# A change to a kernel

A Trainium2 kernel in raw Bass. Each change is traced through the code before it is run; then its result is given, and at the end why.

## The inputs

From the reference program:

~~~python
kernel_name = 'mk_prb_d1_jaxref_r4_42e5b3'
~~~

The reference program's inputs, by name, type and shape:

~~~text
L0_attn_x: float32 [8, 512, 256]
L0_attn_in_proj_w: float32 [512, 256]
L0_attn_in_proj_b: float32 [512]
L0_attn_conv_w: float32 [256, 1, 4]
L0_attn_conv_b: float32 [256]
L0_attn_bc_w: float32 [32, 256]
L0_attn_bc_b: float32 [32]
L0_attn_dt_w: float32 [256, 256]
L0_attn_dt_b: float32 [256]
L0_attn_A_log: float32 [256, 16]
L0_attn_D: float32 [256]
L0_attn_out_w: float32 [256, 256]
L0_attn_out_b: float32 [256]
L0_attn_ln_g: float32 [256]
L0_attn_ln_b: float32 [256]
L0_ffn_rw1: float32 [256, 256]
L0_ffn_rb1: float32 [256]
L0_ffn_rw2: float32 [256, 8]
L0_ffn_rb2: float32 [8]
L0_ffn_we1: float32 [8, 256, 1024]
L0_ffn_be1: float32 [8, 1024]
L0_ffn_we2: float32 [8, 1024, 256]
L0_ffn_be2: float32 [8, 256]
~~~

## The kernel

This version passes the check below. Parts that the changes do not touch are left out, as marked.

~~~python
from contextlib import ExitStack
import concourse.bass as bass
from concourse import mybir
from concourse.alu_op_type import AluOpType as ALU
ACT = mybir.ActivationFunctionType
AX = mybir.AxisListType
F32 = mybir.dt.float32
BF16 = mybir.dt.bfloat16
I32 = mybir.dt.int32
P = 128
B, L, D = 8, 512, 256
KD = D // P
NST, TAPS = 16, 4
E, H, TOPK = 8, 1024, 2
KH = H // P
TOK = B * L
TT = TOK // P
TB = L // P
EPS = 1e-5
MT = TOPK * TOK // P + E - 1
STEPS = 9
assert STEPS * B - 1 == MT
MC = MT + 3
PARTS = 96
BW = H + D
WBUF = 3
RING = 4
DECAYS = 4
# ... lines 29 to 31 left out
C_INB, C_CW, C_CB, C_DTB, C_D, C_AL, C_RB1, C_BCB, NCOL = 0, 4, 12, 14, 16, 18, 50, 52, 53
NBC = 2 * NST
W_IN, W_BC, W_DT, W_OUT, NW = 0, 512, 544, 800, 1056
# ... lines 35 to 37 left out
def build(nc, x, cols, rows, wmix, wroute, brows, we1, we2, consts, constb, out):
    ctx = ExitStack()
    with ctx:
        def sb(name, shape, dt=F32):
            return ctx.enter_context(nc.sbuf_tensor(name, shape, dt))
        def sem(name):
            return ctx.enter_context(nc.semaphore(name))
# ... lines 45 to 56 left out
        col = sb("col", [P, NCOL])
# ... lines 58 to 63 left out
        gid = sb("gid", [P, MC], I32)
# ... lines 65 to 69 left out
        ring = sb("ring", [P, RING, KD, L])
        da = sb("da", [P, DECAYS, KD, L])
        xx = sb("xx", [P, 2, KD, L])
        xnt, xc = xx[:, 0, :, :], xx[:, 1, :, :]
        gd = sb("gd", [P, 2, KD, L])
        gs, dtt = gd[:, 0, :, :], gd[:, 1, :, :]
        xs = sb("xs", [P, KD, L + TAPS - 1])
        sp = sb("sp", [P, KD, L])
        bcs = sp[0:NBC, 1, :]
        y = sb("y", [P, KD, L])
# ... lines 80 to 82 left out
        rep = sb("rep", [P, REPS, 2, L])
# ... lines 84 to 93 left out
        def rsqrt_part(dve, n, res, var, ti, tf, done, c):
            if n > 0:
                dve.wait_ge(done, c + n)
            if n == 0:
                dve.tensor_scalar(var, var, EPS, None, ALU.add).then_inc(done, 1)
            elif n == 1:
                dve.tensor_single_scalar(ti, var.bitcast(I32), 1, ALU.logical_shift_right).then_inc(done, 1)
            elif n == 2:
                dve.tensor_scalar(res.bitcast(I32), ti, -1.0, float(0x5F3759DF), ALU.mult, ALU.add).then_inc(done, 1)
            elif n % 3 == 0:
                dve.tensor_tensor(tf, res, res, ALU.mult).then_inc(done, 1)
            elif n % 3 == 1:
                dve.scalar_tensor_tensor(tf, tf, -0.5, var, ALU.mult, ALU.mult).then_inc(done, 1)
            else:
                dve.scalar_tensor_tensor(res, tf, 1.5, res, ALU.add, ALU.mult).then_inc(done, 1)
# ... lines 109 to 114 left out
        s_w1 = [sem(f"s_w1_{q}") for q in range(WBUF)]
# ... lines 116 to 118 left out
        xnb = [da[:, q, :, :].rearrange("p k (j f) -> p (k j) f", j=2) for q in range(2)]
# ... lines 120 to 130 left out
        xtb = [xnt, xc]
# ... lines 132 to 139 left out
        nslot_big = w1s[:, WBUF - 1, 0, 0:E * MC]
# ... lines 141 to 147 left out
        s_xn_stored = [sem(f"s_xn_stored{q}") for q in range(2)]
# ... lines 149 to 167 left out
        with nc.Block() as block:
            @block.sync
            def _(sync):
# ... lines 171 to 175 left out
                def store(h, q):
                    sync.wait_ge(s_xn, h * 8 + 4 * q + 4)
                    sync.dma_start(xn_v[h * 2 + q], xnb[q]).then_inc(s_xn_stored[q], 16)
# ... lines 179 to 184 left out
            def _(pool):
                for r in range(3):
                    pool.dma_start(spare[32 * r:32 * r + 32, :], brows).then_inc(s_bias_in, 16)
                for i in range(0, B // 2):
                    for q in range(2):
                        n = i * 2 + q
                        xa = xall[:, bass.ts(n, TB), :]
# ... lines 192 to 194 left out
                        pool.tensor_tensor(xa, xa, xnb[q], ALU.add).then_inc(s_residual, 1)
# ... lines 196 to 200 left out
                def link(ins):
                    n[0] += 1
                    ins.then_inc(s_bias_step, 1)
                    pool.wait_ge(s_bias_step, n[0])
                for r in range(3):
                    rows_e = stage1[32 * r:32 * r + E, :]
                    link(pool.tensor_tensor(rows_e, rows_e, rowb[32 * r:32 * r + E, 0:D], ALU.add))
# ... lines 208 to 216 left out
            def _(dve):
# ... lines 218 to 224 left out
                def invert(g):
                    first, last = groups[g]
                    at = slice(first * TB, (last + 1) * TB)
                    dve.wait_ge(s_meanvar, (last + 1) * TB)
                    rsqrt(dve, rstd1[:, at], mv1[:, at, 1], ti1[:, at], tf1[:, at], s_rsqrt, g * RSQ)
                def norm(h, q):
                    if h > 0:
                        dve.wait_ge(s_xn_stored[q], h * 16)
                        dve.wait_ge(s_turned, (h * 2 + q) * 2 - 2)
                        dve.wait_ge(s_residual, h * 2 + q - 1)
                    for j in range(TB):
                        t = (h * 2 + q) * TB + j
                        dve.tensor_scalar(xnb[q][:, j, :], xall[:, t, :], mv1[:, t, 0:1], rstd1[:, t:t + 1],
                                          ALU.subtract, ALU.mult).then_inc(s_xn, 1)
# ... lines 239 to 295 left out
            def _(act):
                act.dma_start(ident[:, :], consts[:, K_ID:K_ID + P]).then_inc(s_const, 16)
                act.dma_start(wr, wroute).then_inc(s_const, 16)
                act.dma_start(col[:, :], cols).then_inc(s_const, 16)
# ... lines 300 to 302 left out
                def copy_xt(h, q):
                    act.wait_ge(s_xt_stored[q], h * 16)
                    for k in range(KD):
                        act.wait_ge(s_turned, h * 4 + 2 * q + k + 1)
                        act.activation(xtb[q][:, k, :], psum[f"up{k}"][:, :], ACT.Copy).then_inc(s_xt_copied, 1)
                def hidden(h, q):
                    for m in range(KD):
                        act.wait_ge(s_route_mm, h * 4 + 2 * q + m + 1)
                        act.activation(rv[q][:, m, :], psum[f"tr{m}"][:, :], ACT.Silu,
                                       bias=col[:, C_RB1 + m:C_RB1 + m + 1]).then_inc(s_route_hidden, 1)
                def copy_logits(h, q):
                    act.wait_ge(s_logits_mm, h * 2 + q + 1)
                    act.activation(logit[:, bass.ts(h * 2 + q, TB), :],
                                   psum["yx"][:, 0:TB * E].rearrange("p (j e) -> p j e", e=E),
                                   ACT.Copy).then_inc(s_logits, 1)
                act.wait_ge(s_const, 48)
                act.activation(scrap[:, 0:1], col[:, 0:1], ACT.Silu).then_inc(s_logits, 1)
                copy_xt(0, 0)
                copy_xt(0, 1)
                hidden(0, 0)
# ... lines 323 to 326 left out
                for i in range(0, B // 2 - 1):
                    copy_xt(i + 1, 0)
                    hidden(i, 1)
                    copy_logits(i, 0)
                    copy_xt(i + 1, 1)
                    hidden(i + 1, 0)
                    copy_logits(i, 1)
                hidden(B // 2 - 1, 1)
# ... lines 335 to 340 left out
        k_iota, k_j = ks[:, K_IOTA - P:K_J - P], ks[:, K_J - P:K_128 - P]
        k_128, k_rst = ks[:, K_128 - P:K_RST - P], ks[:, K_RST - P:K_TOK - P]
        k_tok, k_pad = ks[:, K_TOK - P:K_PAD - P], ks[:, K_PAD - P:NK - P]
        both = th[:, P:2 * P].bitcast(BF16)
        KT = TOPK * TT
        pv = th[:, 256:1024].rearrange("p (n c) -> p n c", c=KT)
        slotf, af, bf, idv, wv, l01, e2 = (pv[:, i, :] for i in range(7))
        sloti, ai, bi = (pv[:, i, :].bitcast(I32) for i in range(7, 10))
        em = pv[:, 10, :]
        cnt, nt, sinc, st = em[:, 0:8], em[:, 8:16], em[:, 16:24], em[:, 24:32]
        st128, unit = em[:, 32:40], em[:, 40:48]
# ... lines 352 to 361 stand in the diff
        s_counts = sem("s_counts")
        s_values = sem("s_values")
        s_pos_onehot = sem("s_pos_onehot")
        s_ids_in = sem("s_ids_in")
# ... lines 366 to 372 stand in the diff
        s_sum = sem("s_sum")
        s_scanned = sem("s_scanned")
        s_a = sem("s_a")
        s_pad = sem("s_pad")
        s_xnt = sem("s_xnt")
        s_xtok = sem("s_xtok")
        s_fr_ready = sem("s_fr_ready")
        s_fr_read = sem("s_fr_read")
        s_tap0 = sem("s_tap0")
        s_taps = sem("s_taps")
# ... lines 383 to 386 left out
        s_conv = sem("s_conv")
# ... lines 388 to 407 left out
        s_hidden = sem("s_hidden")
        s_down_ready = sem("s_down_ready")
        s_weighed = sem("s_weighed")
        s_scattered = sem("s_scattered")
        CT = KD * (TAPS - 1)
        IN = 8
# ... lines 414 to 425 stand in the diff
        front = {use: n for n, use in enumerate(uses)}
        def positive(n):
            return not isinstance(n, int) or n > 0
        with nc.Block() as block:
            @block.sync
            def _(sync):
                def load_xnt(b):
                    sync.wait_ge(s_fr_ready, front["gate", b - 1, 1] + 1)
# ... lines 434 to 446 left out
                def load_w1(b, i):
                    j, q = b * STEPS + i, i % WBUF
                    e = sync.value_load(te_i[0:1, bass.ds(j, 1)], min_val=0, max_val=E - 1)
                    if positive(b) or i >= WBUF:
                        sync.wait_ge(s_up_ready, j * 2 - 2 * WBUF + 2)
                    sync.dma_start(w1s[:, q, :, :],
                                   we1[bass.ds(e, 1)].rearrange("o (k p) h -> p (o k) h", p=P)).then_inc(s_w1[q], 16)
                def store_bc(b):
                    if b == 0:
                        sync.wait_ge(s_first_read, 1)
                    else:
                        sync.wait_ge(s_fr_read, front["bc", b, 0] + 1)
# ... lines 459 to 468 left out
                for i in range(WBUF):
                    load_w1(0, i)
                store_bc(0)
                sync.wait_ge(s_tables, 2)
                for g in range(REPS):
                    load_rep(g)
                sync.dma_start(xtok[:, :, :], xn_v[0]).then_inc(s_xtok, 16)
                for b in range(B):
# ... lines 477 to 488 stand in the diff
                            load_xtok(b)
# ... lines 490 to 496 stand in the diff
                                            bass.IndirectOffsetOnAxis(ap=gid[:, j:j + 1], axis=0)).then_inc(s_gathered[j % 2], 16)
                def scatter(s, b, i):
                    if s > 0:
                        pool.wait_ge(s_scattered, s * 16)
                    if i == 5:
                        pool.wait_ge(s_out_rows, (b + B) * 16)
                    pool.wait_ge(s_weighed, s + 1)
                    pool.indirect_dma_start(out[:, :], bass.IndirectOffsetOnAxis(ap=sid[:, s:s + 1], axis=0), yo[:, :], None,
                                            bounds_check=TOK - 1, oob_is_err=False,
                                            compute_op=ALU.add).then_inc(s_scattered, 16)
                def add_state(b, i, r):
# ... lines 508 to 513 left out
                    pool.tensor_tensor(y[:, :, :], y[:, :, :], ring[:, g % RING, :, :],
                                       ALU.add).then_inc(s_sum, 1)
                def gated(b):
                    pool.wait_ge(s_sum, (b + 1) * NST)
                    pool.wait_ge(s_fr_read, front["gate", b, 1] + 1)
                    pool.tensor_tensor(y[:, :, :], y[:, :, :], gs[:, :, :], ALU.mult).then_inc(s_y_gated, 1)
                def add_eps(b):
                    var = mv[:, :, 1]
                    pool.wait_ge(s_ln_meanvar, (b + 1) * TB)
                    pool.tensor_scalar(var, var, EPS, None, ALU.add).then_inc(s_ln_eps, 1)
                def newton(b):
                    pool.wait_ge(s_ln_seed, b + 1)
                    pool.wait_ge(s_ln_eps, b + 1)
                    pool.tensor_tensor(rt_t[:, :], rstd[:, :], rstd[:, :], ALU.mult).then_inc(s_ln_newton, 1)
                    pool.wait_ge(s_ln_newton, b * 6 + 1)
                    pool.tensor_tensor(rt_t[:, :], rt_t[:, :], mv[:, :, 1], ALU.mult).then_inc(s_ln_newton, 1)
                    pool.wait_ge(s_ln_newton, b * 6 + 2)
                    pool.tensor_scalar(rt_t[:, :], rt_t[:, :], -0.5, 1.5, ALU.mult, ALU.add).then_inc(s_ln_newton, 1)
                    pool.wait_ge(s_ln_newton, b * 6 + 3)
                    pool.tensor_tensor(rstd[:, :], rt_t[:, :], rstd[:, :], ALU.mult).then_inc(s_ln_newton, 1)
                    pool.wait_ge(s_ln_newton, b * 6 + 4)
                    pool.tensor_tensor(rt_t[:, :], mv[:, :, 0], rstd[:, :], ALU.mult).then_inc(s_ln_newton, 1)
                    pool.wait_ge(s_ln_newton, b * 6 + 5)
                    pool.tensor_scalar(rt_t[:, :], rt_t[:, :], -1.0, None, ALU.mult).then_inc(s_ln_newton, 1)
                def finish(b):
                    pool.wait_ge(s_ln_normed, (b + 1) * TB)
                    pool.tensor_tensor(xtok[:, :, :], xtok[:, :, :],
                                       gam[:, :].unsqueeze(1).to_broadcast([P, TB, D]), ALU.mult).then_inc(s_ln_scaled, 1)
                def add_out(b, tiles, scaled):
                    pool.wait_ge(s_scattered, tiles * 16)
                    pool.wait_ge(s_ln_scaled, scaled)
                    pool.dma_start(out_v[b], xtok[:, :, :], accum_op=ALU.add).then_inc(s_out_rows, 16)
                def step(b, i, prev=None, last=False):
                    s = b * STEPS + i
                    if s + 3 < MT:
# ... lines 549 to 551 left out
                    if not (last and i == STEPS - 1):
                        scatter(s, b, i)
                    if i == 2 and prev is not None:
                        add_eps(prev)
                    if i == 3 and prev is not None:
                        newton(prev)
                    if i < IN and not (last and i == IN - 1):
                        add_state(b, i, 1)
                    if i == IN - 1 and not last:
                        gated(b)
# ... lines 562 to 580 stand in the diff
                    for i in range(STEPS):
                        step(b, i, prev=b - 1 if b > 0 else None, last=b == B - 1)
                pool.wait_ge(s_scattered, MT * 16)
                for half in range(2):
                    pool.wait_ge(s_last_scaled[half], 2)
                    pool.dma_start(out_v[B - 1][:, 2 * half:2 * half + 2, :], xtok[:, 2 * half:2 * half + 2, :],
                                   accum_op=ALU.add).then_inc(s_out_rows, 16)
                for q in range(2):
                    pool.wait_ge(s_gathered[q], 16 * ((MT + 1 - q) // 2))
                pool.wait_ge(s_scattered, 16 * MT)
                pool.wait_ge(s_out_rows, 16 * (2 * B + 1))
            @block.scalar
            def _(act):
                act.activation(aneg, aneg, ACT.Exp).then_inc(s_a, 1)
                def conv_in(b, m, f):
# ... lines 596 to 598 left out
                    act.activation(xsv[:, m, :], psum["fr"][:, :], ACT.Identity,
                                   bias=col[:, C_INB + m:C_INB + m + 1]).then_inc(s_fr_read, 1)
# ... lines 601 to 605 left out
                    w = C_CW + TAPS * m
                    act.activation(xc[:, m, :], xs[:, m, 0:L], ACT.Identity, scale=col[:, w:w + 1],
                                   bias=col[:, C_CB + m:C_CB + m + 1]).then_inc(s_tap0, 1)
                def gate_in(b, m, f):
                    if positive(b) and m == 0:
                        act.wait_ge(s_y_gated, b)
                    act.wait_ge(s_fr_ready, f + 1)
                    act.activation(gs[:, m, :], psum["fr"][:, :], ACT.Silu,
                                   bias=col[:, C_INB + KD + m:C_INB + KD + m + 1]).then_inc(s_fr_read, 1)
                def conv_act(b):
                    act.wait_ge(s_taps, (b + 1) * CT)
                    for m in range(KD):
                        act.activation(xc[:, m, :], xc[:, m, :], ACT.Silu).then_inc(s_conv, 1)
                def first_bc():
                    act.wait_ge(s_first_mm, 1)
                    act.wait_ge(s_link, 1)
                    act.wait_ge(s_bias_step, 3)
                    act.activation(bcs, psum[FIRST[0]][0:NBC, :], ACT.Identity,
                                   bias=col[0:NBC, C_BCB:C_BCB + 1]).then_inc(s_first_read, 1)
                def first_dt(m):
# ... lines 626 to 628 left out
                    act.activation(sp[:, m, :], psum[FIRST[m + 1]][:, :], ACT.Abs,
                                   bias=col[:, C_DTB + m:C_DTB + m + 1]).then_inc(s_softplus, 1)
                    act.activation(xsv[:, m, :], psum[FIRST[m + 1]][:, :], ACT.Identity,
                                   bias=col[:, C_DTB + m:C_DTB + m + 1]).then_inc(s_first_read, 1)
                def bc_in(b, f):
                    act.wait_ge(s_fr_ready, f + 1)
                    act.wait_ge(s_dt, b)
                    act.activation(bcs, psum["fr"][0:NBC, :], ACT.Identity,
                                   bias=col[0:NBC, C_BCB:C_BCB + 1]).then_inc(s_fr_read, 1)
                def dt_in(b, m, f):
# ... lines 639 to 641 left out
                    act.activation(sp[:, m, :], psum["fr"][:, :], ACT.Abs,
                                   bias=col[:, C_DTB + m:C_DTB + m + 1]).then_inc(s_softplus, 1)
                    act.activation(xsv[:, m, :], psum["fr"][:, :], ACT.Identity,
                                   bias=col[:, C_DTB + m:C_DTB + m + 1]).then_inc(s_fr_read, 1)
                def exp_dt(b):
                    act.wait_ge(s_softplus, b * 4 + 2)
                    act.activation(sp[:, :, :], sp[:, :, :], ACT.Exp, scale=-1.0).then_inc(s_softplus, 1)
# ... lines 649 to 651 left out
                def start_sum(b):
                    if b > 0:
                        act.wait_ge(s_fr_ready, front["out", b - 1, 1] + 1)
                    else:
                        act.wait_ge(s_tables, 2)
                    act.wait_ge(s_conv, (b + 1) * KD)
                    for m in range(KD):
                        act.activation(y[:, m, :], xc[:, m, :], ACT.Copy, scale=col[:, C_D + m:C_D + m + 1]).then_inc(s_y_start, 1)
                def decay(b, i, r):
# ... lines 661 to 664 left out
                    for k in range(KD):
                        n = i * NU + r
                        act.activation(da[:, g % DECAYS, k, 1:], dtt[:, k, 1:], ACT.Exp,
                                       scale=aneg[:, k, n:n + 1]).then_inc(s_decay, 1)
                def copy_x(j):
                    act.wait_ge(s_x_turned, j + 1)
# ... lines 671 to 686 stand in the diff
                    if n >= 4:
                        act.wait_ge(s_table, n - 3)
                    act.activation(scrap[:, n % 4:n % 4 + 1], col[:, 0:1], func).then_inc(s_table, 1)
                    tables[0] += 1
                def hidden(j, h):
                    act.wait_ge(s_up_ready, j * 2 + h + 1)
                    if h == 0 and j >= HBUF:
                        act.wait_ge(s_down_ready, j - HBUF + 1)
                    act.activation(ht[:, j % HBUF, 4 * h:4 * h + 4, :],
                                   psum[f"up{h}"][:, :].rearrange("p (k c) -> p k c", c=P),
                                   ACT.Silu).then_inc(s_hidden, 1)
                def weigh(j):
# ... lines 699 to 701 left out
                    act.activation(yo[:, :], yx_y, ACT.Copy, scale=wslot[:, bass.ds(j, 1)]).then_inc(s_weighed, 1)
# ... lines 703 to 705 left out
                def seed_exp(b):
                    act.wait_ge(s_ln_log, b + 1)
                    act.activation(rstd[:, :], rt_l[:, :], ACT.Exp, scale=-0.5).then_inc(s_ln_seed, 1)
                def normalise(b):
                    act.wait_ge(s_ln_newton, b * 6 + 6)
                    for j in range(TB):
                        act.activation(xtok[:, j, :], xtok[:, j, :], ACT.Identity, scale=rstd[:, j:j + 1],
                                       bias=rt_t[:, j:j + 1]).then_inc(s_ln_normed, 1)
                def step(b, i):
                    s = b * STEPS + i
                    prepare = b < B - 1
                    if i + 1 < IN and s > 0:
                        decay(b, i + 1, 0)
                    if i == 7 and prepare:
                        ln_dt(b + 1)
                    if s + 1 < MT:
# ... lines 722 to 728 stand in the diff
                    if i in (2, 3) and prepare:
                        conv_in(b + 1, i - 2, front["in", b + 1, i - 2])
                    if i == 4 and prepare:
                        conv_act(b + 1)
                    if i == 5 and prepare:
                        bc_in(b + 1, front["bc", b + 1, 0])
                        dt_in(b + 1, 0, front["dt", b + 1, 0])
                    if i == 6 and prepare:
                        dt_in(b + 1, 1, front["dt", b + 1, 1])
                    if i == 3 and b > 0:
                        seed_root(b - 1)
                    table_of(ACT.Exp)
                    if i == 3 and b > 0:
                        seed_exp(b - 1)
                    if s + 2 < MT:
                        copy_x(s + 2)
                    if i + 1 < IN:
                        decay(b, i + 1, 1)
                    if i == 8 and prepare:
                        for r in range(NU):
                            decay(b + 1, 0, r)
                    if s < MT:
                        weigh(s)
                    if i == 4 and b > 0:
# ... lines 753 to 784 stand in the diff
                act.wait_ge(s_ln_rsqrt, RSQ)
                for j in (0, 1):
                    act.wait_ge(s_last_centred, j + 1)
                    act.activation(xtok[:, j, :], xtok[:, j, :], ACT.Copy, scale=rstd[:, j:j + 1]).then_inc(s_last_scaled[0], 1)
            @block.vector
            def _(dve):
                dve.memset(xs[:, :, 0:TAPS - 1], 0.0).then_inc(s_pad, 1)
                dve.wait_ge(s_a, 1)
                dve.tensor_scalar(aneg, aneg, -1.0, None, ALU.mult).then_inc(s_a, 1)
                dve.wait_ge(s_pad, 1)
                def tap(b, m, t):
                    if t == 1:
                        dve.wait_ge(s_tap0, b * KD + m + 1)
                    else:
                        dve.wait_ge(s_taps, b * CT + (TAPS - 1) * m + t - 1)
                    w = C_CW + TAPS * m + t
                    dve.scalar_tensor_tensor(xc[:, m, :], xs[:, m, t:t + L], col[:, w:w + 1], xc[:, m, :],
                                             ALU.mult, ALU.add).then_inc(s_taps, 1)
                def inputs(b):
# ... lines 804 to 806 left out
                    dve.scalar_tensor_tensor(dtt[:, :, :], xsv, 0.0, sp[:, :, :], ALU.max, ALU.add).then_inc(s_dt, 1)
                    dve.wait_ge(s_dt, b + 1)
                    dve.wait_ge(s_conv, (b + 1) * KD)
                    dve.tensor_tensor(u[:, :, :], xc, dtt[:, :, :], ALU.mult).then_inc(s_dtx, 1)
                def times_b(g):
# ... lines 812 to 816 left out
                    dve.tensor_tensor(drive[:, :, :], u[:, :, :],
                                      rep[:, g % REPS, 0:1, :].to_broadcast([P, KD, L]), ALU.mult).then_inc(s_times_b, 1)
                def scan(g):
# ... lines 820 to 822 left out
                    dve.tensor_tensor_scan(states, da[:, g % DECAYS, :, :].rearrange("p k l -> p (k l)"), states, 0.0,
                                           ALU.mult, ALU.add).then_inc(s_scanned, 1)
                def times_c(g):
# ... lines 826 to 828 left out
                    dve.tensor_tensor(ring[:, g % RING, :, :], drive[:, :, :],
                                      rep[:, g % REPS, 1:2, :].to_broadcast([P, KD, L]), ALU.mult).then_inc(s_times_c, 1)
                def gated(b):
                    dve.wait_ge(s_sum, (b + 1) * NST)
                    dve.wait_ge(s_fr_read, front["gate", b, 1] + 1)
                    dve.tensor_tensor(y[:, :, :], y[:, :, :], gs[:, :, :], ALU.mult).then_inc(s_y_gated, 1)
                def add_xn(b, half):
                    if half == 0:
                        dve.wait_ge(s_xtok, b * 16 + 16)
                    dve.wait_ge(s_fr_ready, front["out", b, half] + 1)
                    two = xtok[:, 2 * half:2 * half + 2, :]
                    dve.tensor_tensor(two, two, psum["fr"][:, :].rearrange("p (j d) -> p j d", j=2), ALU.add).then_inc(s_fr_read, 1)
                def statistics(b, j):
                    if j % 2 == 0:
                        dve.wait_ge(s_fr_read, front["out", b, j // 2] + 1)
# ... lines 844 to 856 left out
                def between(b, i, k):
# ... lines 858 to 866 left out
                    if i in (2, 3) and k >= 5 and b < B - 1:
                        tap(b + 1, i - 2, k - 4)
# ... lines 869 to 879 left out
                def link(ins):
                    steps[0] += 1
                    ins.then_inc(s_link, 1)
# ... lines 883 to 885 left out
                link(dve.tensor_tensor(lg, logit.rearrange("p t e -> p e t"),
                                       rowb[:, D:D + E].unsqueeze(2).to_broadcast([P, E, TT]), ALU.add))
                index = k_iota[:, 0:E].unsqueeze(2).to_broadcast([P, E, TT])
                def largest(of, top, k):
                    best = af[:, k * TT:(k + 1) * TT]
                    link(dve.tensor_reduce(best, of.rearrange("p e t -> p t e"), AX.X, ALU.max))
                    link(dve.tensor_tensor(beats, of, best.unsqueeze(1).to_broadcast([P, E, TT]), ALU.is_equal))
                    link(dve.scalar_tensor_tensor(tmp, index, -float(E), beats, ALU.add, ALU.mult))
                    link(dve.tensor_reduce(bf[:, 0:TT], tmp.rearrange("p e t -> p t e"), AX.X, ALU.min))
                    link(dve.scalar_tensor_tensor(top, index, -float(E),
                                                  bf[:, 0:TT].unsqueeze(1).to_broadcast([P, E, TT]), ALU.add, ALU.is_equal))
                largest(lg, top0, 0)
                link(dve.scalar_tensor_tensor(rank, top0, -3.0e38, lg, ALU.mult, ALU.add))
                largest(rank, top1, 1)
                dve.tensor_tensor(both.rearrange("p (e t) -> p e t", e=E), top0, top1, ALU.add).then_inc(s_both, 1)
                dve.tensor_tensor(l01[:, 0:TT], af[:, TT:2 * TT], af[:, 0:TT], ALU.subtract).then_inc(s_diff, 1)
                dve.wait_ge(s_counts, 2)
                tot = psum["totals"][:, 0:256]
                link(dve.tensor_tensor_scan(incl.rearrange("p e t -> p (e t)"), k_rst, tot, 0.0, ALU.mult, ALU.add))
                link(dve.tensor_tensor(slot, incl, tot.rearrange("p (e t) -> p e t", e=E), ALU.subtract))
                link(dve.tensor_copy(cnt, incl[:, :, TT - 1]))
                link(dve.tensor_tensor(tmp, cnt.unsqueeze(2).to_broadcast([P, E, TT]),
                                       k_128.unsqueeze(1).to_broadcast([P, E, TT]), ALU.is_gt))
                link(dve.tensor_reduce(nt, tmp, AX.X, ALU.add))
                link(dve.memset(unit, 1.0))
                link(dve.tensor_tensor_scan(sinc, unit, nt, 0.0, ALU.mult, ALU.add))
                link(dve.tensor_tensor(st, sinc, nt, ALU.subtract))
                link(dve.tensor_scalar(st128, st, float(P), None, ALU.mult))
                link(dve.tensor_tensor(slot, slot, psum["before"][:, 0:256].rearrange("p (e t) -> p e t", e=E), ALU.add))
                link(dve.tensor_tensor(slot, slot, st128.unsqueeze(2).to_broadcast([P, E, TT]), ALU.add))
                for k, top in enumerate((top0, top1)):
                    link(dve.tensor_tensor(tmp, top, slot, ALU.mult))
                    link(dve.tensor_reduce(slotf[:, k * TT:(k + 1) * TT], tmp.rearrange("p e t -> p t e"), AX.X, ALU.add))
# ... lines 919 to 921 left out
                link(dve.tensor_copy(af, ai))
                link(dve.tensor_copy(bf, bi))
                link(dve.tensor_tensor(idv.rearrange("p (k t) -> p k t", k=TOPK),
                                       k_tok.unsqueeze(1).to_broadcast([P, TOPK, TT]),
                                       bf.rearrange("p (k t) -> p k t", k=TOPK), ALU.subtract))
                dve.wait_ge(s_exp2, 1)
                link(dve.tensor_scalar(l01[:, TT:2 * TT], e2[:, 0:TT], 1.0, None, ALU.add))
                link(dve.reciprocal(wv[:, 0:TT], l01[:, TT:2 * TT]))
                dve.tensor_tensor(wv[:, TT:2 * TT], e2[:, 0:TT], wv[:, 0:TT], ALU.mult).then_inc(s_values, 1)
# ... lines 931 to 966 stand in the diff
                    inputs(b)
                    for i in range(IN):
                        step(b, i)
                for g in (B * NST - 2, B * NST - 1):
                    dve.wait_ge(s_times_c, g + 1)
                    dve.wait_ge(s_sum, g)
                    dve.tensor_tensor(y[:, :, :], y[:, :, :], ring[:, g % RING, :, :], ALU.add).then_inc(s_sum, 1)
                dve.wait_ge(s_sum, B * NST)
                dve.wait_ge(s_fr_read, front["gate", B - 1, 1] + 1)
                for half in range(2):
                    at = slice(half * L // 2, (half + 1) * L // 2)
                    dve.tensor_tensor(y[:, :, at], y[:, :, at], gs[:, :, at], ALU.mult).then_inc(s_y_gated, 1)
                def last_sum(j):
                    dve.wait_ge(s_last_out, j + 1)
                    dve.tensor_tensor(xtok[:, j, :], xtok[:, j, :], psum[LAST[j]][:, 0:D], ALU.add).then_inc(s_last_sum, 1)
# ... lines 982 to 987 left out
                def last_centre(j):
                    dve.wait_ge(s_ln_meanvar, (B - 1) * TB + j + 1)
                    dve.scalar_tensor_tensor(xtok[:, j, :], xtok[:, j, :], mv[:, j, 0:1], gam[:, :],
                                             ALU.subtract, ALU.mult).then_inc(s_last_centred, 1)
# ... lines 992 to 1006 left out
                for j in (2, 3):
                    dve.wait_ge(s_last_centred, j + 1)
                    dve.tensor_scalar(xtok[:, j, :], xtok[:, j, :], rstd[:, j:j + 1], None, ALU.mult).then_inc(s_last_scaled[1], 1)
            @block.tensor
            def _(pe):
                def project(at, rows_out, f, src):
                    if positive(f):
                        pe.wait_ge(s_fr_read, f)
                    for k in range(KD):
                        mm = pe.matmul(psum["fr"][0:rows_out, :], wm[:, k, at:at + rows_out], src[:, k, :],
                                       start=(k == 0), stop=(k == KD - 1))
                    mm.then_inc(s_fr_ready, 1)
                def proj_in(b, m, f):
                    if m == 0:
                        pe.wait_ge(s_xnt, b * 16 + 16)
                    project(W_IN + m * P, P, f, xnt)
                def proj_bc(b, f):
                    pe.wait_ge(s_conv, b * KD + KD)
                    project(W_BC, NBC, f, xc)
                def proj_dt(m, f):
                    project(W_DT + m * P, P, f, xc)
                def proj_out(b, half):
                    pe.wait_ge(s_y_gated, b + 1)
                    pe.wait_ge(s_fr_read, front["out", b, half])
                    for c in range(2):
                        j = 2 * half + c
                        dst = psum["fr"][:, c * D:(c + 1) * D]
                        pe.matmul(dst, sel[:, E:E + 1].to_broadcast([PARTS, P]), bpart[:, H:BW],
# ... lines 1035 to 1039 left out
                def last_out(j):
                    pe.wait_ge(s_y_gated, B + j // 2)
                    if j == 0:
                        pe.wait_ge(s_fr_read, front["out", B - 2, 1] + 3)
                    if j in (1, 2):
                        pe.wait_ge(s_hidden, 2 * MT)
                    if j == 3:
                        pe.wait_ge(s_weighed, MT)
                    dst = psum[LAST[j]][:, 0:D]
                    pe.matmul(dst, sel[:, E:E + 1].to_broadcast([PARTS, P]), bpart[:, H:BW], start=True, stop=False)
# ... lines 1050 to 1060 left out
                def expert(j):
                    return pe.value_load(te_i[0:1, bass.ds(j, 1)], min_val=0, max_val=E - 1)
                def up(b, i, e, h):
                    j, q = b * STEPS + i, i % WBUF
                    if h == 0:
                        pe.wait_ge(s_x_copied, j + 1)
                        pe.wait_ge(s_w1[q], b * (16 * STEPS // WBUF) + 16 * (i // WBUF) + 16)
# ... lines 1068 to 1070 left out
                    pe.matmul(bank[:, :], bup[:, bass.ds(e, 1), :],
                              sel[:, 4 * h:4 * h + 4].unsqueeze(2).to_broadcast([PARTS, 4, P]),
                              start=True, stop=False)
                    for c in range(4):
                        at = (4 * h + c) * P
                        for k in range(KD):
                            mm = pe.matmul(bank[:, c * P:(c + 1) * P], w1s[:, q, k, at:at + P], xgt[:, k, :],
                                           start=False, stop=(c == 3 and k == KD - 1))
                    mm.then_inc(s_up_ready, 1)
                def down(j, e, half):
                    if half == 0:
# ... lines 1082 to 1085 left out
                        pe.matmul(yx_y, sel[:, bass.ds(e, 1)].to_broadcast([PARTS, P]), bpart[:, H:BW],
                                  start=True, stop=False)
                    pe.wait_ge(s_hidden, j * 2 + half + 1)
                    for k in range(half * KH // 2, (half + 1) * KH // 2):
                        mm = pe.matmul(yx_y, ht[:, j % HBUF, k, :], w2[:, bass.ds(e, 1), k, :], start=False, stop=(k == KH - 1))
                    if half == 1:
                        mm.then_inc(s_down_ready, 1)
                def step(b, i, e, e_next):
                    s = b * STEPS + i
                    prepare = b < B - 1
                    if s + 1 < MT:
# ... lines 1097 to 1099 left out
                    if i in (2, 3) and prepare:
                        proj_in(b + 1, i - 2, front["in", b + 1, i - 2])
                    if i == 5 and prepare:
                        proj_bc(b + 1, front["bc", b + 1, 0])
                    if i == 6 and prepare:
                        proj_dt(1, front["dt", b + 1, 1])
# ... lines 1106 to 1112 stand in the diff
                    if s < MT:
                        down(s, e, 0)
# ... lines 1115 to 1121 stand in the diff
                    return e_next, e_after
                pe.wait_ge(s_wmix, 16)
                proj_in(0, 0, 0)
                pe.wait_ge(s_both, 1)
# ... lines 1126 to 1138 stand in the diff
                def first(bank, at, rows_out):
                    for k in range(KD):
                        mm = pe.matmul(psum[bank][0:rows_out, :], wm[:, k, at:at + rows_out], xc[:, k, :],
# ... lines 1142 to 1156 stand in the diff
                    up(0, 0, e, h)
                turn_x(1)
                e_next = expert(1)
                for b in range(B):
                    for i in range(STEPS):
                        e, e_next = step(b, i, e, e_next)
# ... lines 1163 to 1166 left out
def kernel(**inputs):
# ... lines 1168 to 1176 left out
    pairs = np.arange(NBC).reshape(2, NST).T.reshape(-1)
    bcb = np.concatenate([a["attn_bc_b"][pairs], np.zeros(P - NBC, np.float32)])
# ... lines 1179 to 1183 left out
    lay = {
        "x": a["attn_x"].reshape(TOK, D),
        "cols": np.concatenate([by_part(a["attn_in_proj_b"]), a["attn_conv_w"].reshape(KD, P, TAPS).transpose(1, 0, 2).reshape(P, -1),
# ... lines 1187 to 1199 left out
    lay["consts"] = np.concatenate([
        np.eye(P, dtype=np.float32), one * p, one * np.arange(MC, dtype=np.float32),
        one * (P * np.arange(TT, dtype=np.float32)), one * reset,
        p[:, None] + P * np.arange(TT, dtype=np.float32) - TOK, p[:, None] + TOK], axis=1)
# ... lines 1204 to 1211 left out
    res = nc.dram_tensor("out_0", (TOK, D), F32, kind="ExternalOutput").ap()
    build(nc, *args, res)
    r = run_bass_kernel_spmd(nc, [arrays], core_ids=[0])
    return r.results[0]["out_0"].reshape(B, L, D)
~~~

## The check

Each version is built for the chip and then run in the instruction-level simulator with its race detector on. The run must end, and the outputs must be finite and agree with the reference within bounds. A version can fail by a data race, a semaphore race, a deadlock, NaN or inf, wrong values, a read of memory that it has not written, or a refusal by the build. The simulator fills memory that was never written with NaN and refuses most reads of bytes that still belong to an earlier tile. The race detector takes semaphore waits and drains, with what follows from them, as order. Queue order serves between TensorE's matmuls and transposes, except in the row-tile case below; on another engine it does not order a compute instruction's write after an earlier compute instruction's read, whatever the distance. It also counts as data races, when nothing orders them, two engines on one PSUM bank and 32-partition quadrant, reads included; two matmuls from different row tiles of one tiling mode into one bank and quadrant; and two Pool instructions in which different Q7 cores both read or both write the same 16 partitions, the cores being counted from each operand's start partition. A wait on an engine's compute instruction covers its earlier compute instructions. Most reads of SBUF or PSUM bytes last written under another tensor's name are refused, padding included.

## Change 1, to the kernel above

~~~diff
--- before.py
+++ after.py
@@ -352,10 +352,12 @@
         CH = 8
         NCH = KT // CH
         ob = [ring[:, q, :, :].rearrange("p k (a c) -> p (k a) c", c=P) for q in range(2)]
-        pair = [a.rearrange("p b k l -> p (b k l)") for a in (da[:, 0:2, :, :], gd[:, :, :, :])]
-        oa = [a[:, 2 * CH * MC:3 * CH * MC].rearrange("p (a c) -> p a c", c=MC) for a in pair]
-        ov = [a[:, 0:2 * CH * MC].rearrange("p (a v c) -> p a v c", v=2, c=MC) for a in pair]
+        placed = da.rearrange("p b k l -> p (b k l)")
+        ov = [placed[:, q * 2 * CH * MC:(q + 1) * 2 * CH * MC].rearrange("p (a v c) -> p a v c", v=2, c=MC)
+              for q in range(2)]
+        products = [a[:, k, :] for a in (ring[:, 2, :, :], ring[:, 3, :, :], da[:, 3, :, :]) for k in range(KD)]
         s_link = sem("s_link")
+        s_products = sem("s_products")
         s_diff = sem("s_diff")
         s_exp2 = sem("s_exp2")
         s_both = sem("s_both")
@@ -366,7 +368,6 @@
         s_expert = sem("s_expert")
         s_first_mm = sem("s_first_mm")
         s_first_read = sem("s_first_read")
-        s_tile_onehot = sem("s_tile_onehot")
         s_weights_in = sem("s_weights_in")
         s_placed = sem("s_placed")
         s_tables = sem("s_tables")
@@ -414,12 +415,12 @@
         NU = NST // IN
         xsv = xs[:, :, TAPS - 1:]
         yx_y, tr_x = psum["yx"][:, 0:D], psum["up0"][:, 0:D]
-        uses = [("in", 0, 0), ("in", 0, 1)]
+        uses = [("in", 0, 0), ("in", 0, 1), ("gate", 0, 0), ("gate", 0, 1)]
         FIRST = ("up1", "yx", "tr0")
         for b in range(B):
             if b > 0:
                 uses.append(("out", b - 1, 1))
-            uses += [("gate", b, 0), ("gate", b, 1)]
+                uses += [("gate", b, 0), ("gate", b, 1)]
             if b < B - 1:
                 uses += [("in", b + 1, 0), ("in", b + 1, 1), ("bc", b + 1, 0), ("dt", b + 1, 0), ("dt", b + 1, 1)]
             uses.append(("out", b, 0))
@@ -477,12 +478,12 @@
                     for i in range(STEPS):
                         if i == 1 and b < B - 1:
                             load_xnt(b + 1)
+                        if b * STEPS + i + WBUF < MT:
+                            load_w1(b + (i + WBUF) // STEPS, (i + WBUF) % STEPS)
                         for r in range(NU if i < IN else 0):
                             g = b * NST + i * NU + r + REPS
                             if g < B * NST:
                                 load_rep(g)
-                        if b * STEPS + i + WBUF < MT:
-                            load_w1(b + (i + WBUF) // STEPS, (i + WBUF) % STEPS)
                         if i == 5 and b < B - 1:
                             store_bc(b + 1)
                         if i == 7 and b > 0:
@@ -490,7 +491,7 @@
             @block.gpsimd
             def _(pool):
                 def gather(j):
-                    pool.wait_ge(s_tables, 2)
+                    pool.wait_ge(s_tables, 1)
                     if j > 1:
                         pool.wait_ge(s_x_turned, j - 1)
                     pool.indirect_dma_start(xg[:, j % 2, :], None, xn_d[:, :],
@@ -562,19 +563,31 @@
                     if i == 4 and prev is not None:
                         finish(prev)
                         add_out(prev, s + 1, prev + 1)
-                def ids_in(n):
+                def first_taps(m):
+                    pool.wait_ge(s_tap0, m + 1)
+                    for t in range(1, TAPS):
+                        if t > 1:
+                            pool.wait_ge(s_taps, (TAPS - 1) * m + t - 1)
+                        at = (TAPS - 1) * m + t
+                        pool.wait_ge(s_products, at)
+                        pool.tensor_tensor(xc[:, m, :], xc[:, m, :], products[at - 1], ALU.add).then_inc(s_taps, 1)
+                def weights_in(n):
                     q = n % 2
-                    pool.wait_ge(s_values, 1)
                     if n > 1:
                         pool.wait_ge(s_placed, n - 1)
-                    pool.wait_ge(s_tile_onehot, n + 1)
-                    pool.tensor_tensor(ov[q][:, :, 0, :], oa[q],
-                                       idv[:, bass.ts(n, CH)].unsqueeze(2).to_broadcast([P, CH, MC]),
-                                       ALU.mult).then_inc(s_ids_in, 1)
+                    for c in range(CH):
+                        at = n * CH + c
+                        ins = pool.tensor_scalar(ov[q][:, c, 1, :], k_j, af[:, at:at + 1], wv[:, at:at + 1],
+                                                 ALU.is_equal, ALU.mult)
+                    ins.then_inc(s_weights_in, 1)
+                for m in range(KD):
+                    first_taps(m)
+                for q in range(2):
+                    pool.wait_ge(s_xn_stored[q], 16 * B // 2)
+                pool.wait_ge(s_values, 1)
                 for n in range(NCH):
-                    ids_in(n)
+                    weights_in(n)
                 pool.wait_ge(s_out_rows, 16 * B)
-                pool.wait_ge(s_tables, 2)
                 for j in range(3):
                     gather(j)
                 for b in range(B):
@@ -671,16 +684,6 @@
                     if positive(j):
                         act.wait_ge(s_up_ready, j * 2)
                     act.activation(xgt[:, :, :], tr_x.rearrange("p (k c) -> p k c", k=KD), ACT.Copy).then_inc(s_x_copied, 1)
-                def weights_in(n):
-                    q = n % 2
-                    act.wait_ge(s_values, 1)
-                    if n > 1:
-                        act.wait_ge(s_placed, n - 1)
-                    act.wait_ge(s_tile_onehot, n + 1)
-                    for c in range(CH):
-                        at = n * CH + c
-                        act.activation(ov[q][:, c, 1, :], oa[q][:, c, :], ACT.Copy,
-                                       scale=wv[:, at:at + 1]).then_inc(s_weights_in, 1)
                 tables = [0]
                 def table_of(func):
                     n = tables[0]
@@ -722,7 +725,7 @@
                         table_of(ACT.Silu)
                         for h in range(2):
                             hidden(s + 1, h)
-                    if i in (0, 1):
+                    if i in (0, 1) and b > 0:
                         gate_in(b, i, front["gate", b, i])
                     if i == 0 and b > 0:
                         start_sum(b)
@@ -753,32 +756,36 @@
                         normalise(b - 1)
                     if i == 6 and prepare:
                         exp_dt(b + 1)
+                def products_of(m):
+                    for t in range(1, TAPS):
+                        w = C_CW + TAPS * m + t
+                        act.activation(products[(TAPS - 1) * m + t - 1], xs[:, m, t:t + L], ACT.Copy,
+                                       scale=col[:, w:w + 1]).then_inc(s_products, 1)
                 conv_in(0, 0, 0)
+                products_of(0)
                 conv_in(0, 1, 1)
+                products_of(1)
                 act.wait_ge(s_diff, 1)
                 act.activation(e2[:, 0:TT], l01[:, 0:TT], ACT.Exp).then_inc(s_exp2, 1)
-                for n in range(NCH):
-                    if n == 4:
-                        conv_act(0)
-                    if n == 5:
-                        first_bc()
-                    weights_in(n)
+                for m in range(KD):
+                    gate_in(0, m, front["gate", 0, m])
+                conv_act(0)
+                first_bc()
                 for m in range(KD):
                     first_dt(m)
                 exp_dt(0)
+                copy_x(0)
                 ln_dt(0)
+                table_of(ACT.Silu)
+                for h in range(2):
+                    hidden(0, h)
+                copy_x(1)
                 table_of(ACT.Exp)
                 act.wait_ge(s_a, 2)
                 for r in range(NU):
                     decay(0, 0, r)
-                copy_x(0)
                 decay(0, 1, 0)
-                table_of(ACT.Silu)
-                for h in range(2):
-                    hidden(0, h)
-                copy_x(1)
                 start_sum(0)
-                table_of(ACT.Exp)
                 for b in range(B):
                     for i in range(STEPS):
                         step(b, i)
@@ -931,36 +938,32 @@
                 def one_hot(n):
                     q = n % 2
                     if n > 1:
-                        dve.wait_ge(s_ids_in, n - 1)
-                        dve.wait_ge(s_weights_in, (n - 1) * CH)
-                    dve.tensor_tensor(oa[q], k_j.unsqueeze(1).to_broadcast([P, CH, MC]),
-                                      af[:, bass.ts(n, CH)].unsqueeze(2).to_broadcast([P, CH, MC]),
-                                      ALU.is_equal).then_inc(s_tile_onehot, 1)
-                    if n > 1:
                         dve.wait_ge(s_placed, n - 1)
+                    for c in range(CH):
+                        at = n * CH + c
+                        ins = dve.tensor_scalar(ov[q][:, c, 0, :], k_j, af[:, at:at + 1], idv[:, at:at + 1],
+                                                ALU.is_equal, ALU.mult)
+                    ins.then_inc(s_ids_in, 1)
                     dve.tensor_tensor(ob[q], k_iota.unsqueeze(1).to_broadcast([P, CH, P]),
                                       bf[:, bass.ts(n, CH)].unsqueeze(2).to_broadcast([P, CH, P]),
                                       ALU.is_equal).then_inc(s_pos_onehot, 1)
                 for q in range(2):
                     dve.wait_ge(s_xn_stored[q], 16 * B // 2)
-                for m in range(KD):
-                    for n in (2 * m, 2 * m + 1):
-                        one_hot(n)
-                    for t in range(1, TAPS):
-                        tap(0, m, t)
+                for n in range(3):
+                    one_hot(n)
                 big = nslot_big.rearrange("p (c e) -> p c e", e=E)
                 link(dve.tensor_tensor(big, st.unsqueeze(1).to_broadcast([P, MC, E]),
                                        k_j.unsqueeze(2).to_broadcast([P, MC, E]), ALU.is_le))
                 link(dve.tensor_reduce(wslot[:, :], big, AX.X, ALU.add))
                 dve.tensor_scalar(te_i[:, :], wslot[:, :], -1.0, None, ALU.add).then_inc(s_expert, 1)
-                for n in range(4, NCH):
+                for n in range(3, NCH):
                     one_hot(n)
                 dve.wait_ge(s_placed, NCH)
                 ids = psum["up0"][:, 0:MC]
                 dve.wait_ge(s_expert, 1)
+                dve.tensor_scalar(gid[:, :], ids, k_pad, float(TOK - 1), ALU.add, ALU.min).then_inc(s_tables, 1)
                 link(dve.tensor_scalar(sid[:, :], ids, k_pad, None, ALU.add))
                 dve.tensor_copy(wslot[:, :], psum["up0"][:, MC:2 * MC]).then_inc(s_tables, 1)
-                dve.tensor_scalar(gid[:, :], ids, k_pad, float(TOK - 1), ALU.add, ALU.min).then_inc(s_tables, 1)
                 for r in range(DECAYS):
                     dve.memset(da[:, r, :, 0], 0.0).then_inc(s_scanned, 1)
                 for b in range(B):
@@ -1106,7 +1109,7 @@
                     if s + 1 < MT:
                         up(b, i + 1, e_next, 1)
                     e_after = expert(s + 2) if s + 2 < MT else None
-                    if i == 0:
+                    if i == 0 and b > 0:
                         proj_in(b, KD, front["gate", b, 0])
                     if i == 5 and prepare:
                         proj_dt(0, front["dt", b + 1, 0])
@@ -1115,7 +1118,7 @@
                         if s + 2 < MT:
                             turn_x(s + 2)
                         down(s, e, 1)
-                    if i == 0:
+                    if i == 0 and b > 0:
                         proj_in(b, KD + 1, front["gate", b, 1])
                     if i == 8 and prepare:
                         proj_out(b, 0)
@@ -1126,13 +1129,15 @@
                 pe.matmul(psum["before"][:, 0:256], tri, both, start=True, stop=True).then_inc(s_counts, 1)
                 pe.matmul(psum["totals"][:, 0:256], ones, both, start=True, stop=True).then_inc(s_counts, 1)
                 proj_in(0, 1, 1)
+                for m in range(KD):
+                    proj_in(0, KD + m, front["gate", 0, m])
                 def place(q, a, first, last):
                     return pe.matmul(psum["up0"][:, 0:2 * MC], ob[q][:, a, :],
                                      ov[q][:, a, :, :].rearrange("p v c -> p (v c)"), start=first, stop=last)
                 def chunk(n):
                     pe.wait_ge(s_pos_onehot, n + 1)
                     pe.wait_ge(s_ids_in, n + 1)
-                    pe.wait_ge(s_weights_in, (n + 1) * CH)
+                    pe.wait_ge(s_weights_in, n + 1)
                     for a in range(CH):
                         mm = place(n % 2, a, n == 0 and a == 0, n == NCH - 1 and a == CH - 1)
                     mm.then_inc(s_placed, 1)
@@ -1142,15 +1147,14 @@
                                        start=(k == 0), stop=(k == KD - 1))
                     mm.then_inc(s_first_mm, 1)
                 for n in range(NCH):
-                    if n == 4:
-                        pe.wait_ge(s_conv, KD)
-                        first(FIRST[0], W_BC, NBC)
-                        for m in range(KD):
-                            first(FIRST[m + 1], W_DT + m * P, P)
                     chunk(n)
+                pe.wait_ge(s_conv, KD)
+                first(FIRST[0], W_BC, NBC)
+                for m in range(KD):
+                    first(FIRST[m + 1], W_DT + m * P, P)
                 pe.wait_ge(s_first_read, 3)
+                pe.wait_ge(s_tables, 2)
                 turn_x(0)
-                pe.wait_ge(s_tables, 2)
                 e = expert(0)
                 pe.wait_ge(s_bias_parts, 2)
                 for h in range(2):
~~~

### Trace

**Step 1. Hunks in order.**
- H1: `oa` and `pair` go. `ov[q]` becomes two runs of `da`. `products` is six [P,512] views of ring slots 2 and 3 and da slot 3. `s_products` is new.
- H2: `s_tile_onehot` is removed.
- H3: `uses` gets gate 0 at the front.
- H4: sync issues `load_w1` before `load_rep`.
- H5: `gather` waits `s_tables` 1.
- H6: Pool gets `first_taps` and `weights_in`; `ids_in` and the wait `s_tables` 2 go.
- H7: Act loses `weights_in`.
- H8: Act's batch-0 gates leave the steps.
- H9: Act gets `products_of`, and its prologue is reordered.
- H10: DVE `one_hot` writes ids with `tensor_scalar`, its batch-0 taps go, and `gid` is written first.
- H11, H12: PE's batch-0 gates leave the steps.
- H13: PE issues the gates before the chunks and waits `s_weights_in` n+1.
- H14: `first` follows all chunks, and `s_tables` 2 precedes `turn_x(0)`.

**Step 2. Sizes.** MT = 64+7 = 71, MC = 74, KT = 64, CH = 8, NCH = 8. Each `ov[q]` holds 2·8·74 = 1184 elements, so the two span 0..2367 of `placed`. da slot 3 starts at 3072, so `products[4]` and `products[5]` are clear of them. `ob` fills ring slots 0 and 1 (8·128 = 1024 each), and products 0..3 take slots 2 and 3. No live overlap exists among these views. The definitions of `lg`, `top0`, `tmp`, `slot` and `incl` are left out, so whether any lies in ring 2..3, da 2..3 or gd cannot be settled here.

**Step 3. Front indices.** Old order: in, in, then gate, gate from b = 0. New order: in 0, in 1, gate 2, gate 3, and the loop skips gates at b = 0. All indices stay the same. `load_xnt(1)` waits `s_fr_ready` 4, which comes after gate 3's matmuls read `xnt`. `in 1,0` is f = 4 and waits `s_fr_read` 4, supplied by two `conv_in` and two `gate_in`.

**Step 4. Batch-0 taps on Pool.** `products_of(0)` writes products 0,1,2 with `s_products` 1..3, and m = 1 gives 3,4,5 with 4..6. `first_taps(m)` waits `s_tap0` m+1 and `s_products` 3m+t, then reads `products[3m+t-1]`. The indices match. In-place updates of `xc[:, m]` wait `s_taps` 3m+t-1 for t > 1; m = 0 and m = 1 are disjoint. The last increment makes 6 = CT, which `conv_act(0)` awaits. The arithmetic equals the old fused tap up to rounding.
Do the products read `xs` before it is written? `conv_in` ends with tap 0 reading `xs[:, m, 0:L]`, pads included. The waits for that are in left-out lines 601 to 605 and come earlier on the same queue. Columns 512..514 belong to the same `xsv` write.

**Step 5. Write after read on `xs`.** `first_dt(m)` overwrites `xsv` on Act after Act's own product reads, and queue order does not serve. Pool waits `s_products` 6 before its last tap, and Act waits `s_taps` 6 in `conv_act(0)`; that chain orders them.

**Step 6. Two engines incrementing `s_taps`.** Pool gives 1..6 and DVE gives 7 onward. DVE's first batch-1 tap waits `s_tap0` 3, raised by Act after `conv_act(0)` saw 6. No wait can be met by the wrong increments.

**Step 7. Placement loop.** Trip n = 0: DVE writes ids and `ob[0]`, Pool writes weights, PE waits 1, 1, 1. Trip n = 2: both writers wait `s_placed` 1, meaning chunk 0 has read q = 0. Trip n = 7: they wait `s_placed` 6, which covers chunk 5 on q = 1. Each writer increments once per chunk for its values, on the last of its eight `tensor_scalar` instructions, and a wait on an instruction covers earlier ones. DVE fills v = 0, Pool fills v = 1, at disjoint bytes. The product of the equality with `idv` or `wv` is the old value.
`af`, `idv` and `wv` precede `s_values`, which Pool awaits; DVE's last use of `link` before them follows its usual wait pattern, partly left out. Both engines await both `s_xn_stored` at 64 before overwriting `xnb`.
Operands are legal as to memory: all SBUF, fp32, [P,1] scalars of one dtype. The Trainium skill does not list Pool's `tensor_scalar` pointer forms; Pool already runs that instruction with immediates.

**Step 8. Reuse of the product memory.** DVE memsets `da[:, 3, :, 0]` after `s_placed` 8. That follows `s_weights_in` 8, and Pool issued it after all taps, so the reads are covered. Ring 2 is rewritten by `times_c(2)`, after `inputs(0)` waits `s_conv`. `decay` needs `dtt` from DVE; its waits are left out, but `ln_dt(0)` and `inputs(0)` sit behind `s_tables` 2 through `copy_x(0)`.

**Step 9. Gates on `gs`.** Act writes gd slot 0 after `s_fr_ready` 3 and 4. `oa` and `ov` no longer live there. The first reader, `gated(0)`, waits `s_fr_read` 4. PE alternates bank fr with `s_fr_read` 2 and 3, so there is no bank conflict.

**Step 10. `s_tables` 1.** The first increment now sits on the `gid` write, the only table that `gather` needs. `sid` and `wslot` come second. The first scatter waits `s_weighed` 1, and Act passes `start_sum(0)`'s `s_tables` 2 first. What `xg` might share with `k_pad` is left out.
`turn_x(0)` overwrites up0 only after `s_tables` 2, when DVE's reads of ids and weights are done.

**Step 11. Deadlock.** Pool's taps need Act's two `conv_in`. Act then waits `s_diff`, produced before DVE needs anything from Pool. Act's gates need PE, which issues them before chunk 0. Act waits `s_taps` 6 from Pool with PE free, so the chunks proceed.
`s_expert` follows `one_hot(2)`, which needs only chunk 0. `first` needs `s_conv` 2, and `first_dt` gives `s_first_read` 3.
`copy_x(0)` waits on PE and gather 0, neither waiting on later Act work; the `s_out_rows` producers are unseen but unchanged. `up(0)` needs `s_x_copied` 1 and w1 slot 0, loaded before sync blocks on `store_bc(0)`. Act then runs `hidden(0)` before `copy_x(1)`, matching PE's up before `turn_x(1)`. DVE's `inputs(0)` needs `ln_dt(0)`, which follows `copy_x(0)`, and nothing in that path needs `inputs(0)`.

**Step 12. Sync order.** At trip s, `load_w1` for s+3 waits `s_up_ready` 2(s+3)-6+2 = 2s+2, that is up(s), issued by PE in step s-1. Reps through 2(s-1)+1+REPS are already issued by then, so a delayed rep closes no cycle. In the middle (b = 3, i = 4, s = 31) the wait is 64; the last load is s = 67, tile 70, waiting for 136.

**Step 13. `table_of` counting.** The removed call lowers the counter and the increments together, so `s_table` n-3 still matches.

**Step 14. Weighing.** No printed line gives a fault. The riskiest new access is Pool's read and Act's write of products in ring and da. Its reuse is closed by `pool.wait_ge(s_products, at)` with `act.wait_ge(s_taps, (b + 1) * CT)`, and for DVE's memset of `da[:, 3, :, 0]` by the wait on `s_placed` 8. The residue is aliasing of routing scratch with ring, da or gd in left-out lines, which would show as a race. The forecast is a pass.

Verdict before the run: it passes the check (chance of passing: 70 in 100).

### Result

The version passed the check. It also gave the right result on a Trainium2 chip.

## Why change 1 passed

A near version failed with a data race:

~~~text
PsumBankConflict: PSUM bank conflict (core 0): PE WRITE(ps_up0) and the earlier DVE READ(ps_up0) both use PSUM bank 0, partitions 0-31, and nothing orders them: the earlier instruction is DVE instruction #274 and engine PE is only synchronized with DVE instructions through #272.
Prior Instruction I-5629 : DVE TensorCopy wait:S[s_link]>=38 out=[dt.float32@wslot_set:[[74, 128], [1, 74]]] in=[dt.float32@ps_up0_set+74:[[512, 128], [1, 74]]]  update:S[s_tables]++1
[cut]
~~~

From that version to this one:

~~~diff
--- before.py
+++ after.py
@@ -1154,6 +1154,6 @@
                     first(FIRST[m + 1], W_DT + m * P, P)
                 pe.wait_ge(s_first_read, 3)
+                pe.wait_ge(s_tables, 2)
                 turn_x(0)
-                pe.wait_ge(s_tables, 2)
                 e = expert(0)
                 pe.wait_ge(s_bias_parts, 2)
~~~

The place where the near version broke is PSUM tensor `up0`. PE places the ids and weights there, DVE reads them into `gid`, `sid` and `wslot`, and PE's `turn_x(0)` then overwrites them.

In the kernel before the change, `gid` was written last, and `gather` waited for `s_tables` 2. A turn that follows gather 0 therefore came after all three reads. The change writes `gid` first, with its own increment, and lets `gather` start at `pool.wait_ge(s_tables, 1)`. The gather route now covers only that first read.

The `pe.wait_ge(s_tables, 2)`, moved from below `turn_x(0)` to above it, restores the order. The second increment is on the `wslot` copy, and a wait on it covers DVE's earlier instructions, including the `sid` one.

The near version differs only in having that wait below `turn_x(0)`. Its message names PE's write of `ps_up0` against DVE instruction #274, the `TensorCopy` to `wslot` that increments `s_tables`, with PE synchronized only through #272. By the code's order #272 is likely the `gid` write, known to PE through the gather; the body of `turn_x` is left out.

The deciding rule comes from the check and the message: two engines on one PSUM bank and quadrant need an order. The Trainium skill's PSUM page also makes such a collision a hardware error.

The trace in hindsight. The forecast was right. Step 10 decided it: "`turn_x(0)` overwrites up0 only after `s_tables` 2" is the protection whose absence the near run shows, though step 14 ranked the product buffers as riskier.

Step 12 is false in "Reps through 2(s-1)+1+REPS": with s = 9b+i the code gives 16b+2i-1+REPS, equal only at b = 0. At s = 31 that is 55+REPS, not 61+REPS. Its waits 64 and 136 are right.

Steps 2, 4, 7, 8, 10 and 11 rested partly on left-out lines. The pass settles, for the simulator, the doubts about scratch aliasing in step 2, Pool's pointer scalars in step 7 and what `xg` shares in step 10; the chip result was right too.

To carry over. When a change lets a consumer start after the first of several reads of a PSUM bank, check that the next writer of that bank waits for the last read before it writes, not just before its later work.
